# A change to a kernel

A Trainium2 kernel in Tile for eight cores. Each change is traced through the code before it is run; then its result is given, and at the end why.

## The inputs

From the reference program:

~~~python
kernel_name = 'mk_adj_resnorm_d4_adj_512_a36b6e'
~~~

The reference program's inputs, by name, type and shape, before any split over the cores:

~~~text
x: bfloat16 [2708, 512]
adj: bfloat16 [2708, 2708]
L1_gnn_W_sa: bfloat16 [512, 512]
L1_gnn_a_sa: bfloat16 [1, 1024]
L1_gnn_W_gcnb: bfloat16 [512, 512]
L1_gnn_b_gcnb: bfloat16 [512]
L1_gnn_Wa: bfloat16 [1, 1024]
L1_gnn_ba: bfloat16 [1]
L1_gnn_Wb: bfloat16 [1, 1024]
L1_gnn_bb: bfloat16 [1]
L2_gnn_weight: bfloat16 [4, 512, 512]
L3_gnn_W: bfloat16 [512, 512]
L3_gnn_b: bfloat16 [512]
~~~

## The kernel

This version passes the check below.

~~~python
import concourse.bass as bass
import concourse.tile as tile
from concourse import mybir
from concourse.expressions import smin
from concourse.libnrt import CoreAddress, get_dma_mask_from_physical, logical_to_physical_core_id
from concourse.masks import make_identity
BF = mybir.dt.bfloat16
F32 = mybir.dt.float32
AL = mybir.AluOpType
AF = mybir.ActivationFunctionType
ET = mybir.EngineType
GROUPS = [list(range(8))]
N = 2708
D = 512
NT = 22
R = 340
TG = ((0, 8), (8, 8), (16, 5))
MS = (128, 128, 84)
CO = (0, 128, 256)
TGF = (tuple(range(0, 8)), tuple(range(8, 16)), tuple(range(16, 22)))
WX = 514
def input_shard_spec():
    return {}
def kernel(tc, ins, outs):
    from contextlib import ExitStack
    with ExitStack() as st:
        st.enter_context(tc.manual_schedule(engines={ET.PE, ET.Activation, ET.DVE, ET.Pool}))
        body(tc, ins, outs, st, ExitStack)
def body(tc, ins, outs, st, ExitStack):
    nc = tc.nc
    x, adj, out = ins["x"], ins["adj"], outs[0]
    pe, act, dve, pool_e = nc.tensor, nc.scalar, nc.vector, nc.gpsimd
    big = st.enter_context(tc.sbuf_pool(name="big", bufs=1))
    wts = st.enter_context(tc.sbuf_pool(name="wts", bufs=1))
    mid = st.enter_context(tc.sbuf_pool(name="mid", bufs=1))
    tmp = st.enter_context(tc.sbuf_pool(name="tmp", bufs=2))
    sml = st.enter_context(tc.sbuf_pool(name="sml", bufs=4))
    ps = st.enter_context(tc.psum_pool(name="ps", bufs=1, reuse_waits="tile"))
    stx = ExitStack()
    stp = stx.enter_context(tc.sbuf_pool(name="stp", bufs=1))
    def cut(k):
        return CO[k], CO[k] + MS[k]
    def nnd_tile(name):
        return ps.tile([128, D], F32, name=name, tag="nnd", bufs=4)
    def w_tile(name):
        return ps.tile([128, D], F32, name=name, tag="w", bufs=2)
    def tr_tile(name):
        return ps.tile([128, 8, 128], BF, name=name, tag="tr", bufs=1)
    def sm_tile(name, n):
        return ps.tile([128, n], F32, name=name, tag="sm", bufs=1)
    rot = [0]
    def tr_any(name):
        i = rot[0] % 3
        rot[0] += 1
        if i == 0:
            return tr_tile(name)
        return ps.tile([128, 8, 128], BF, name=name, tag="w", bufs=2)
    def ev_act(o, i):
        act.activation(o, i, AF.Copy)
    def ev_dve(o, i):
        dve.tensor_copy(o, i)
    AT = big.tile([128, NT, R], BF, name="AT")
    MN = big.tile([128, NT, R], BF, name="MN")
    INC = big.tile([128, NT, R], BF, name="INC", tag="IE")
    X0 = big.tile([128, NT, D], BF, name="X0", tag="B0")
    SCR = big.tile([128, NT, D], BF, name="SCR", tag="B2")[:].rearrange("p t d -> p (t d)")
    An = [stp.tile([128, N], BF, name=f"An{k}") for k in range(3)]
    xo = [stp.tile([128, D], BF, name=f"xo{k}") for k in range(3)]
    NH = 11 * 128
    def load_X(eng, t0, t1):
        eng.dma_start(out=X0[:, t0:t1, :], in_=x[t0 * 128 : t1 * 128, :].rearrange("(t p) d -> p t d", p=128))
    load_X(nc.scalar, 0, 3)
    pid = nc.sync.partition_id()
    rows_main = adj[0:2688, :].rearrange("(t q l) c -> q t l c", q=8, l=16)
    xrows = x[0:2688, :].rearrange("(t q l) c -> q t l c", q=8, l=16)
    last0 = 2688 + smin(pid * 4, 16)
    def load_A(k, a, b):
        t0, n = TG[k]
        if k < 2:
            nc.sync.dma_start(out=An[k][:, a:b], in_=adj[bass.ds(pid * 128 + 1024 * k, 128), a:b])
            return
        nc.sync.dma_start(
            out=An[k][0 : 16 * n, a:b],
            in_=rows_main[bass.ds(pid, 1), t0 : t0 + n, :, a:b].rearrange("q t l c -> (q t) l c"),
        )
        if k == 2:
            nc.sync.dma_start(out=An[2][80:84, :], in_=adj[bass.ds(last0, 4), :])
    def load_xo(k):
        t0, n = TG[k]
        if k < 2:
            nc.sync.dma_start(out=xo[k][:], in_=x[bass.ds(pid * 128 + 1024 * k, 128), :])
            return
        nc.sync.dma_start(
            out=xo[k][0 : 16 * n, :],
            in_=xrows[bass.ds(pid, 1), t0 : t0 + n].rearrange("q t l c -> (q t) l c"),
        )
        if k == 2:
            nc.sync.dma_start(out=xo[2][80:84, :], in_=x[bass.ds(last0, 4), :])
    def w_dma(t, src):
        nc.sync.dma_start(out=t[:], in_=src.rearrange("(b p) o -> p b o", p=128))
    ident = wts.tile([128, 128], BF, name="ident")
    make_identity(nc, ident[:])
    pool_e.memset(AT[:, 21, :], 0.0)
    pool_e.memset(X0[:, 21, :], 0.0)
    ones = wts.tile([128, 128], BF, name="ones")
    dve.memset(ones[:], 1.0)
    mhalf = wts.tile([128, 2], F32, name="mhalf")
    dve.memset(mhalf[:, 0:1], -0.5)
    dve.memset(mhalf[:, 1:2], 0.5)
    warm = sml.tile([128, 1], F32, name="warm", bufs=1)
    act.activation(warm[:], mhalf[:, 0:1], AF.Exp)
    load_A(0, 0, NH)
    load_A(0, NH, N)
    load_A(1, 0, N)
    load_X(nc.sync, 3, 8)
    load_X(nc.sync, 8, 16)
    load_A(2, 0, N)
    load_X(nc.sync, 16, 21)
    nc.sync.dma_start(out=X0[0:20, 21, :], in_=x[2688:2708, :])
    load_xo(0)
    vaR = stp.tile([24, 128], BF, name="vaR")
    for i, nm in enumerate(("L1_gnn_a_sa", "L1_gnn_Wa", "L1_gnn_Wb")):
        nc.sync.dma_start(out=vaR[i * 8 : i * 8 + 8, :], in_=ins[nm][:, :].rearrange("o (b p) -> (o b) p", p=128))
    Wsa = wts.tile([128, 4, D], BF, name="Wsa")
    w_dma(Wsa, ins["L1_gnn_W_sa"][:, :])
    load_xo(1)
    load_xo(2)
    bab = wts.tile([128, 2], BF, name="bab")
    nc.sync.dma_start(out=bab[:, 0:1], in_=ins["L1_gnn_ba"][:].partition_broadcast(128))
    nc.sync.dma_start(out=bab[:, 1:2], in_=ins["L1_gnn_bb"][:].partition_broadcast(128))
    Wg = wts.tile([128, 4, D], BF, name="Wg")
    w_dma(Wg, ins["L1_gnn_W_gcnb"][:, :])
    bg = wts.tile([128, D], BF, name="bg")
    nc.sync.dma_start(out=bg[:], in_=ins["L1_gnn_b_gcnb"][:].partition_broadcast(128))
    wp0 = sm_tile("warmup", 512)
    for _ in range(34):
        pe.matmul(wp0[:, 0:128], ones[:], ones[:], start=True, stop=True)
    cnt, s_, sb, red, mg = [None] * 3, [None] * 3, [None] * 3, [None] * 3, {}
    def get_s(k, cm):
        M = MS[k]
        cnt[k] = cm
        s_[k] = sml.tile([128, 1], F32, name=f"s{k}", bufs=1)
        pool_e.tensor_tensor(s_[k][:M], cm[:M], mhalf[:M, 0:1], op=AL.pow)
    def cnt_dve(k):
        M = MS[k]
        ca = sml.tile([128, 1], F32, name="ca", bufs=1)
        cb = sml.tile([128, 1], F32, name="cb", bufs=1)
        dve.tensor_scalar(SCR[:M, 0:NH], An[k][:M, 0:NH], 0.0, None, op0=AL.is_gt, op1=AL.add, accum_out=ca[:M])
        dve.tensor_scalar(SCR[:M, NH:N], An[k][:M, NH:N], 0.0, None, op0=AL.is_gt, op1=AL.add, accum_out=cb[:M])
        cm = sml.tile([128, 1], F32, name=f"cnt{k}", bufs=1)
        dve.tensor_scalar(cm[:M], ca[:M], cb[:M], 1e-24, op0=AL.add, op1=AL.max)
        get_s(k, cm)
    def cnt_pe(k):
        M = MS[k]
        cp = sm_tile("cp", 1)
        for g in range(3):
            for i, t in enumerate(TGF[g]):
                pe.matmul(cp[:M, :], mg[k, g][:, i, :M], ones[:, 0:1], start=(t == 0), stop=(t == 21))
        cm = sml.tile([128, 1], F32, name=f"cnt{k}", bufs=1)
        dve.tensor_scalar(cm[:M], cp[:M, :], 1e-24, None, op0=AL.max)
        get_s(k, cm)
    def s_diag(k):
        M = MS[k]
        dg = tmp.tile([128, 128], BF, name="dg")
        dve.tensor_scalar(dg[:M, :M], ident[:M, :M], s_[k][:M], None, op0=AL.mult)
        return dg
    def s_bcast(k, dg):
        M = MS[k]
        sb_ps = sm_tile("sbps", 128)
        pe.matmul(sb_ps[:, :M], ones[:M, :], dg[:M, :M], start=True, stop=True)
        sb[k] = sml.tile([128, 128], BF, name=f"sb{k}", bufs=1)
        dve.tensor_copy(sb[k][:, :M], sb_ps[:, :M])
    def tr(k, g):
        M = MS[k]
        c0, c1 = cut(k)
        pt = tr_any("pt")
        for i, t in enumerate(TGF[g]):
            w = 20 if t == 21 else 128
            pe.transpose(pt[:w, i, :M], An[k][:M, t * 128 : t * 128 + w], ident[:M, :M])
        t0, n = TG[g]
        ev_act(AT[:, t0 : t0 + n, c0:c1], pt[:, :n, :M])
        if g == 2:
            ev_act(AT[0:20, 21, c0:c1], pt[:20, 5, :M])
    def mask(k, g):
        M = MS[k]
        c0, c1 = cut(k)
        t0, n = TGF[g][0], len(TGF[g])
        m = mg[k, g] = stp.tile([128, 8, 128], BF, name="mg", bufs=6)
        dve.tensor_scalar(m[:, :n, :M], AT[:, t0 : t0 + n, c0:c1], 0.0, None, op0=AL.is_gt)
    def muladd(k, g):
        M = MS[k]
        c0, c1 = cut(k)
        t0, n = TGF[g][0], len(TGF[g])
        m = mg[k, g]
        dve.tensor_tensor(m[:, :n, :M], m[:, :n, :M], sb[k][:, :M].unsqueeze(1).to_broadcast([128, n, M]), op=AL.mult)
        dve.tensor_tensor(INC[:, t0 : t0 + n, c0:c1], m[:, :n, :M], AT[:, t0 : t0 + n, c0:c1], op=AL.add)
    sa = [None] * 3
    def rowsum(k):
        M = MS[k]
        sa[k] = sml.tile([128, 1], F32, name=f"sa{k}", bufs=1)
        act.activation(SCR[:M, N : 2 * N], An[k][:M, :], AF.Copy, accum_out=sa[k][:M])
    def edge(k):
        M = MS[k]
        ed = sml.tile([128, 1], F32, name="ed")
        dve.scalar_tensor_tensor(ed[:M], cnt[k][:M], s_[k][:M], sa[k][:M], op0=AL.mult, op1=AL.add)
        red[k] = sml.tile([128, 1], F32, name=f"red{k}", bufs=1)
        dve.reciprocal(red[k][:M], ed[:M])
    y = [nnd_tile(f"y{k}") for k in range(3)]
    y2v = y[2][:].rearrange("p (a b) -> p a b", a=4)
    def l0(k, g, ts=None):
        c0, c1 = cut(k)
        M = MS[k]
        for t in ts or TGF[g]:
            if k < 2:
                pe.matmul(y[k][:M, :], INC[:, t, c0:c1], X0[:, t, :], start=(t == 0), stop=(t == 21))
            else:
                for d in range(4):
                    pe.matmul(y2v[:, d, :M], X0[:, t, d * 128 : d * 128 + 128], INC[:, t, c0:c1],
                              start=(t == 0 and d == 0), stop=(t == 21), skip_group_check=True)
    def ln_a(h, M):
        bs = sml.tile([128, 6], F32, name="bs")
        dve.bn_stats(bs[:M], h[:M])
        mv = sml.tile([128, 2], F32, name="mv")
        dve.bn_aggr(mv[:M], bs[:M])
        return mv
    def ln_b(mv, M, eps=1e-5):
        ve = sml.tile([128, 2], F32, name="ve")
        dve.tensor_scalar(ve[:M, 0:1], mv[:M, 1:2], eps, None, op0=AL.add)
        pool_e.tensor_tensor(ve[:M, 1:2], ve[:M, 0:1], mhalf[:M, 0:1], op=AL.pow)
        return ve
    def ln_c(h, mv, ve, M, outap):
        dve.tensor_scalar(outap, h[:M], mv[:M, 0:1], ve[:M, 1:2], op0=AL.subtract, op1=AL.mult)
    def layernorm(h, M, outap, eps=1e-5):
        mv = ln_a(h, M)
        ln_c(h, mv, ln_b(mv, M, eps), M, outap)
    def send(cc, sem, X, src, k, a, b, sa_=None):
        t0, n = TG[k]
        sa_ = a if sa_ is None else sa_
        if k < 2:
            return cc.remote_dma_broadcast_einops(
                X[:, t0 : t0 + n, a:b], src[:, sa_ : sa_ + b - a], remote_sem=sem, repeat="R p d -> S p R d")
        inc = cc.remote_dma_broadcast_einops(
            X[:, t0 : t0 + n, a:b], src[0 : 16 * n, sa_ : sa_ + b - a], remote_sem=sem,
            repeat="R (t l) d -> S (R l) t d", sizes={"t": n})
        if k == 2:
            inc += cc.remote_dma_broadcast_einops(
                X[0:32, 21, a:b], src[80:84, sa_ : sa_ + b - a], remote_sem=sem, repeat="R p d -> S (R p) d")
        return inc
    def recv(cc, sem, inc, X, k, a, b):
        t0, n = TG[k]
        acq = [X[:, t0 : t0 + n, a:b]]
        if k == 2:
            acq.append(X[0:32, 21, a:b])
        cc.wait_inc(sem, inc, acquire=acq)
    X1f = big.tile([128, NT, WX // 2], F32, name="X1", tag="B1")
    X1 = X1f[:].bitcast(BF)
    pool_e.memset(X1f[:, 21, :], 0.0)
    x1f = [mid.tile([128, WX // 2], F32, name=f"x1_{k}") for k in range(3)]
    x1 = [t[:].bitcast(BF) for t in x1f]
    x1T = [None] * 3
    slk = [None] * 3
    ucb = wts.tile([128, 8], BF, name="ucb")
    ulrep = wts.tile([128, 4, 128], BF, name="ulrep")
    slb = mid.tile([128, R], F32, name="slb")
    va = wts.tile([128, 24], BF, name="va")
    def transposed(src, k, name, evac):
        M = MS[k]
        pt = tr_tile("ptt")
        for b in range(4):
            pe.transpose(pt[:, b, :M], src[:M, b * 128 : b * 128 + 128], ident[:M, :M])
        dst = mid.tile([128, 4, 128], BF, name=name, tag=f"xT{k}", bufs=1)
        evac(dst[:, :, :M], pt[:, 0:4, :M])
        return dst
    def u_prep():
        ptv = tr_any("ptv")
        pe.transpose(ptv[:, 0, 0:24], vaR[:, :], ident[:24, :24])
        ev_act(va[:], ptv[:, 0, 0:24])
        WsaT = stp.tile([128, 4, D], BF, name="WsaT")
        for ob in range(4):
            pt = tr_any("ptw")
            for ib in range(4):
                pe.transpose(pt[:, ib, :], Wsa[:, ib, ob * 128 : ob * 128 + 128], ident[:])
            ev_act(WsaT[:, ob, :], pt[:, 0:4, :].rearrange("p a b -> p (a b)"))
        def fin():
            ucp = sm_tile("ucp", 8)
            for ib in range(4):
                for ob in range(4):
                    pe.matmul(ucp[:, ib : ib + 5 : 4], WsaT[:, ob, ib * 128 : ib * 128 + 128], va[:, ob : ob + 5 : 4],
                              start=(ob == 0), stop=(ob == 3))
            dve.tensor_copy(ucb[:], ucp[:])
            dve.tensor_copy(ulrep[:], ucb[:, 0:4].unsqueeze(2).to_broadcast([128, 4, 128]))
        return fin
    incs1 = [0] * 3
    slp = [None]
    def x1_tr(k):
        x1T[k] = transposed(x1[k], k, f"x1T{k}", ev_act)
    def x1_s(cc, k):
        M = MS[k]
        c0, c1 = cut(k)
        if slp[0] is None:
            slp[0] = w_tile("slp")
        sp = sm_tile("sp", 2)
        for d in range(4):
            pe.matmul(sp[:M, :], x1T[k][:, d, :M], ucb[:, d : d + 5 : 4], start=(d == 0), stop=(d == 3))
        dve.tensor_copy(x1f[k][:M, D // 2 : WX // 2], sp[:M, 1:2])
        slk[k] = sml.tile([128, 1], F32, name=f"slk{k}", bufs=1)
        dve.tensor_copy(slk[k][:M], sp[:M, 0:1])
        incs1[k] = send(cc, cc.sems[k], X1f, x1f[k], k, 0, WX // 2)
        for d in range(4):
            pe.matmul(slp[0][:, c0:c1], ulrep[:, d, :], x1T[k][:, d, :M], start=(d == 0), stop=(d == 3))
    with tc.collective(replica_groups=GROUPS, shared_outs=[X1f[:]], sems=3) as cc:
        cnt_dve(0)
        tr(0, 0)
        mask(0, 0)
        tr(0, 1)
        tr(0, 2)
        dg0 = s_diag(0)
        s_bcast(0, dg0)
        muladd(0, 0)
        for g in range(3):
            tr(1, g)
        l0(0, 0)
        mask(0, 1)
        muladd(0, 1)
        for g in range(3):
            mask(1, g)
        cnt_pe(1)
        rowsum(0)
        rowsum(1)
        mask(0, 2)
        muladd(0, 2)
        l0(0, 1, TGF[1][:4])
        dg1 = s_diag(1)
        s_bcast(1, dg1)
        muladd(1, 0)
        l0(0, 1, TGF[1][4:])
        for g in range(3):
            tr(2, g)
        rowsum(2)
        l0(1, 0)
        muladd(1, 1)
        for g in range(3):
            mask(2, g)
        cnt_pe(2)
        muladd(1, 2)
        l0(0, 2)
        ufin = u_prep()
        edge(0)
        h0 = tmp.tile([128, D], F32, name="h")
        dve.scalar_tensor_tensor(h0[:], y[0][:], red[0][:], xo[0][:], op0=AL.mult, op1=AL.add)
        dg2 = s_diag(2)
        s_bcast(2, dg2)
        mv0 = ln_a(h0, 128)
        ve0 = ln_b(mv0, 128)
        muladd(2, 0)
        ln_c(h0, mv0, ve0, 128, x1[0][:, 0:D])
        l0(1, 1)
        ufin()
        muladd(2, 1)
        l0(1, 2, TGF[2][:3])
        x1_tr(0)
        l0(1, 2, TGF[2][3:])
        x1_s(cc, 0)
        edge(1)
        h1 = tmp.tile([128, D], F32, name="h")
        dve.scalar_tensor_tensor(h1[:], y[1][:], red[1][:], xo[1][:], op0=AL.mult, op1=AL.add)
        muladd(2, 2)
        mv1 = ln_a(h1, 128)
        ve1 = ln_b(mv1, 128)
        edge(2)
        ln_c(h1, mv1, ve1, 128, x1[1][:, 0:D])
        l0(2, 0)
        l0(2, 1)
        l0(2, 2)
        x1_tr(1)
        psA = [nnd_tile("psA0")]
        def mm_a(g, d, ts=None):
            for t in ts or TGF[g]:
                pe.matmul(psA[d][:, :R], X1[:, t, d * 128 : d * 128 + 128], AT[:, t, :], start=(t == 0), stop=(t == 21))
        yT = tmp.tile([128, 4, 128], BF, name="yT", tag="plT")
        ev_act(yT[:, 0:2, : MS[2]], y2v[:, 0:2, : MS[2]])
        ev_dve(yT[:, 2:4, : MS[2]], y2v[:, 2:4, : MS[2]])
        psA += [nnd_tile(f"psA{d}") for d in range(1, 4)]
        recv(cc, cc.sems[0], incs1[0], X1f, 0, 0, WX // 2)
        mm_a(0, 0, TGF[0][:3])
        x1_s(cc, 1)
        pty = tr_tile("pty")
        M = MS[2]
        for d in range(4):
            pe.transpose(pty[:M, d, :], yT[:, d, :M], ident[:])
        h2 = tmp.tile([128, D], F32, name="h")
        dve.scalar_tensor_tensor(h2[:M], pty[:M, 0:4, :].rearrange("p a b -> p (a b)"), red[2][:M], xo[2][:M],
                                 op0=AL.mult, op1=AL.add)
        mv2 = ln_a(h2, M)
        ve2 = ln_b(mv2, M)
        def mask_nz(k):
            c0, c1 = cut(k)
            dve.tensor_scalar(MN[:, :, c0:c1], AT[:, :, c0:c1], 0.0, None, op0=AL.not_equal)
        mask_nz(0)
        ln_c(h2, mv2, ve2, M, x1[2][:M, 0:D])
        mask_nz(1)
        mm_a(0, 0, TGF[0][3:])
        mm_a(0, 1)
        mm_a(0, 2, TGF[0][:5])
        x1_tr(2)
        mm_a(0, 2, TGF[0][5:])
        mm_a(0, 3, TGF[0][:1])
        x1_s(cc, 2)
        dve.tensor_copy(slb[:], slp[0][:, :R])
        mm_a(0, 3, TGF[0][1:])
        for k in (1, 2):
            recv(cc, cc.sems[k], incs1[k], X1f, k, 0, WX // 2)
    stx.close()
    md2 = st.enter_context(tc.sbuf_pool(name="md2", bufs=1, reuse_waits="tile"))
    X2 = big.tile([128, NT, D], BF, name="X2", tag="B0")
    pool_e.memset(X2[:, 21, :], 0.0)
    P1 = big.tile([128, NT, D], BF, name="P1", tag="B2")
    pool_e.memset(P1[:, 21, :], 0.0)
    E = big.tile([128, NT, R], BF, name="E", tag="IE")
    nsr = wts.tile([128, 2, NT], F32, name="nsr")
    W2 = [md2.tile([128, 4, D], BF, name=f"W2_{i}") for i in range(4)]
    W3 = md2.tile([128, 4, D], BF, name="W3")
    b3 = md2.tile([128, D], BF, name="b3")
    lrs = {}
    def e_lr(u):
        lrs[u] = tmp.tile([128, 2, R], F32, name="lr", bufs=3)
        for i in range(2):
            t = 2 * u + i
            (pool_e if t % 3 == 2 else dve).tensor_scalar(
                lrs[u][:, i, :], slb[:], nsr[:, 0, t : t + 1], nsr[:, 1, t : t + 1], op0=AL.add, op1=AL.max)
        act.activation(E[:, 2 * u : 2 * u + 2, :], lrs[u][:], AF.Exp, scale=-0.99)
    def e_nsr(g):
        a, b = TGF[g][0], TGF[g][-1] + 1
        dve.tensor_scalar(nsr[:, 0, a:b], X1f[:, a:b, D // 2], 100.0 / 99.0, None, op0=AL.mult)
        dve.tensor_scalar(nsr[:, 1, a:b], X1f[:, a:b, D // 2], 1.0 / 99.0, None, op0=AL.mult)
    for d in range(4):
        mm_a(1, d)
    for d in range(4):
        mm_a(2, d)
    AxT = mid.tile([128, 4, R], BF, name="AxT")
    NU = NT // 2
    for u in range(NU + 1):
        if u < NU:
            for g in range(3):
                if 2 * u == TGF[g][0]:
                    e_nsr(g)
                    if g == 2:
                        for w in W2 + [W3]:
                            dve.memset(w[0:1, 0, 0:1], 0.0)
                        dve.memset(b3[0:1, 0:1], 0.0)
            e_lr(u)
            if u == 0:
                mask_nz(2)
        if u == NU:
            ev_act(AxT[:, 1, :], psA[1][:, :R])
        if u >= 1:
            a, b = 2 * u - 2, 2 * u
            dve.tensor_tensor(E[:, a:b, :], E[:, a:b, :], MN[:, a:b, :], op=AL.mult)
        if u == NU - 1:
            ev_dve(AxT[:, 0, :], psA[0][:, :R])
    ev_dve(AxT[:, 2, :], psA[2][:, :R])
    ev_act(AxT[:, 3, :], psA[3][:, :R])
    ES = P1[:, 0:8, :].rearrange("p t d -> p (t d)")[:, 0 : 11 * R].rearrange("p (t r) -> p t r", r=R)
    def esum_tree():
        dve.tensor_tensor(ES[:, 0:11, :], E[:, 0:11, :], E[:, 11:22, :], op=AL.add)
        dve.tensor_tensor(ES[:, 0:5, :], ES[:, 0:5, :], ES[:, 6:11, :], op=AL.add)
        dve.tensor_tensor(ES[:, 0:3, :], ES[:, 0:3, :], ES[:, 3:6, :], op=AL.add)
    for i in range(4):
        w_dma(W2[i], ins["L2_gnn_weight"][i])
    w_dma(W3, ins["L3_gnn_W"][:, :])
    nc.sync.dma_start(out=b3[:], in_=ins["L3_gnn_b"][:].partition_broadcast(128))
    esum_tree()
    x2 = [mid.tile([128, D], BF, name=f"x2_{k}", tag=f"xr{k}", bufs=2) for k in range(3)]
    psE, smb, xb, att, ra, eps_, ExT = {}, {}, {}, {}, {}, {}, {}
    def mm_e(k, d, ts=range(22)):
        c0, c1 = cut(k)
        if k not in psE:
            psE[k] = nnd_tile(f"psE{k}")
        pv = psE[k][:].rearrange("p (a b) -> p a b", a=4)
        for t in ts:
            pe.matmul(pv[:, d, : MS[k]], X1[:, t, d * 128 : d * 128 + 128], E[:, t, c0:c1], start=(t == 0), stop=(t == 21))
    def mm_esum(k):
        M = MS[k]
        c0, c1 = cut(k)
        smb[k] = sm_tile("smb", 1)
        for t in range(3):
            pe.matmul(smb[k][:M, :], ES[:, t, c0:c1], ones[:, 0:1], start=(t == 0), stop=(t == 2))
        eps_[k] = sml.tile([128, 1], F32, name="eps")
        act.activation(eps_[k][:M], slk[k][:M], AF.Exp, scale=0.01)
        pv = psE[k][:].rearrange("p (a b) -> p a b", a=4)
        ExT[k] = tmp.tile([128, 4, 128], BF, name="ExT", tag="plT")
        ev_act(ExT[k][:, 0:2, :M], pv[:, 0:2, :M])
        ev_dve(ExT[k][:, 2:4, :M], pv[:, 2:4, :M])
        ra[k] = sml.tile([128, 2], F32, name="ra")
        dve.scalar_tensor_tensor(ra[k][:M, 0:1], eps_[k][:M], 1e-5, smb[k][:M, :], op0=AL.mult, op1=AL.add)
        dve.reciprocal(ra[k][:M, 1:2], ra[k][:M, 0:1])
        dve.tensor_tensor(ra[k][:M, 0:1], ra[k][:M, 1:2], att[k][:M, 0:1], op=AL.mult)
    sma = [None]
    def mm_att(k):
        M = MS[k]
        c0, c1 = cut(k)
        if sma[0] is None:
            sma[0] = sm_tile("sma", 6)
        sm = sma[0][:M, 2 * k : 2 * k + 2]
        n = 0
        for d in range(4):
            for lhs, off in ((AxT[:, d, c0:c1], 8 + d), (x1T[k][:, d, :M], 12 + d)):
                pe.matmul(sm, lhs, va[:, off : off + 9 : 8], start=(n == 0), stop=(n == 7))
                n += 1
    def att_fin(k):
        M = MS[k]
        sm = sma[0][:M, 2 * k : 2 * k + 2]
        zab = sml.tile([128, 2], F32, name="zab")
        dve.tensor_tensor(zab[:M], sm, bab[:M], op=AL.add)
        act.activation(zab[:M], zab[:M], AF.Tanh, scale=0.5)
        att[k] = sml.tile([128, 2], F32, name="att")
        dve.tensor_scalar(att[k][:M], zab[:M], 0.5, 0.5, op0=AL.mult, op1=AL.add)
    def mm_wb(k):
        M = MS[k]
        c0, c1 = cut(k)
        wb = w_tile("wb")
        for d in range(4):
            pe.matmul(wb[:M, :], AxT[:, d, c0:c1], Wg[:, d, :], start=(d == 0), stop=(d == 3))
        xb[k] = md2.tile([128, D], F32, name=f"xb{k}", tag=f"acc{k}")
        dve.tensor_tensor(xb[k][:M], wb[:M], bg[:M], op=AL.add)
        act.activation(xb[k][:M], xb[k][:M], AF.Copy, scale=att[k][:M, 1:2])
    incs2 = [0] * 3
    def fin1(cc, k):
        M = MS[k]
        wa = w_tile("wa")
        for d in range(4):
            pe.matmul(wa[:M, :], ExT[k][:, d, :M], Wsa[:, d, :], start=(d == 0), stop=(d == 3))
        z = tmp.tile([128, D], F32, name="z")
        dve.scalar_tensor_tensor(z[:M], wa[:M], ra[k][:M, 0:1], xb[k][:M], op0=AL.mult, op1=AL.add)
        act.activation(z[:M], z[:M], AF.Tanh, scale=0.5)
        h = tmp.tile([128, D], F32, name="h")
        dve.scalar_tensor_tensor(h[:M], z[:M], 0.5, x1[k][:M, 0:D], op0=AL.mult, op1=AL.add)
        layernorm(h, M, x2[k][:M])
    x2T = [None] * 3
    def x2_tr(k):
        x2T[k] = transposed(x2[k], k, f"x2T{k}", ev_act)
    def wmm(w, k, lhs, W, first, last):
        M = MS[k]
        for d in range(4):
            pe.matmul(w[:M, :], lhs(d), W[:, d, :], start=(first and d == 0), stop=(last and d == 3))
    def tm(T, k):
        return lambda d: T[:, d, : MS[k]]
    def row_tile(k, name):
        return md2.tile([128, D], BF, name=f"{name}{k}", tag=f"r{k}", bufs=2)
    def row_evac(k, name, src):
        M = MS[k]
        r = row_tile(k, name)
        ev_act(r[:M], src[:M])
        return r
    def q3(cc, k):
        w = w_tile("q3")
        wmm(w, k, tm(x2T[k], k), W2[3], True, True)
        incs2[k] = send(cc, cc.sems[k], X2, row_evac(k, "q3", w), k, 0, D)
        recv(cc, cc.sems[k], incs2[k], X2, k, 0, D)
    def st_w(S, name, W, k):
        S[k] = nnd_tile(f"{name}{k}")
        if k < 2:
            wmm(S[k], k, tm(x2T[k], k), W, True, False)
            return
        v = S[k][:].rearrange("p (a b) -> p a b", a=4)
        for o in range(4):
            for d in range(4):
                pe.matmul(v[:, o, : MS[k]], W[:, d, o * 128 : o * 128 + 128], x2T[k][:, d, : MS[k]],
                          start=(o == 0 and d == 0), stop=False, skip_group_check=True)
    def st_a(S, X, k, ts, first=False, last=True):
        M = MS[k]
        c0, c1 = cut(k)
        if k < 2:
            for t in ts:
                pe.matmul(S[k][:M, :], AT[:, t, c0:c1], X[:, t, :], start=(first and t == ts[0]), stop=(last and t == 21))
            return
        v = S[k][:].rearrange("p (a b) -> p a b", a=4)
        for t in ts:
            for o in range(4):
                pe.matmul(v[:, o, :M], X[:, t, o * 128 : o * 128 + 128], AT[:, t, c0:c1],
                          start=(first and o == 0 and t == ts[0]), stop=(last and t == 21), skip_group_check=True)
    def t2_evac(S, split=False):
        M = MS[2]
        v = S[2][:].rearrange("p (a b) -> p a b", a=4)
        T = tmp.tile([128, 4, 128], BF, name="T2", tag="plT")
        if split:
            ev_act(T[:, 0:2, :M], v[:, 0:2, :M])
            ev_dve(T[:, 2:4, :M], v[:, 2:4, :M])
        else:
            ev_act(T[:, :, :M], v[:, :, :M])
        return T
    def t2_rows(T):
        M = MS[2]
        pt = tr_tile("t2r")
        for d in range(4):
            pe.transpose(pt[:M, d, :], T[:, d, :M], ident[:])
        return pt[:, 0:4, :].rearrange("p a b -> p (a b)")
    DTt = []
    degs = [wts.tile([128, 3], F32, name=f"deg{k}") for k in range(3)]
    def deg_tree():
        DT = big.tile([128, NT, R], BF, name="DT", tag="IE")
        DTt.append(DT)
        dve.tensor_tensor(DT[:, 0:11, :], MN[:, 0:11, :], MN[:, 11:22, :], op=AL.add)
        n = 11
        while n > 1:
            h_ = n // 2
            dve.tensor_tensor(DT[:, 0:h_, :], DT[:, 0:h_, :], DT[:, n - h_ : n, :], op=AL.add)
            n -= h_
    def deg_fin():
        dp = sm_tile("dp", 3)
        for k in range(3):
            M = MS[k]
            c0, c1 = cut(k)
            pe.matmul(dp[:M, k : k + 1], DTt[0][:, 0, c0:c1], ones[:, 0:1], start=True, stop=True)
        for k in range(3):
            M = MS[k]
            dk = degs[k]
            dve.tensor_scalar(dk[:M, 0:1], dp[:M, k : k + 1], 1.0, None, op0=AL.max)
            dve.tensor_scalar(dk[:M, 1:2], dk[:M, 0:1], 1.0, None, op0=AL.add)
            dve.scalar_tensor_tensor(dk[:M, 2:3], dk[:M, 0:1], 1e-5, dk[:M, 0:1], op0=AL.mult, op1=AL.mult)
    G0, G1, G2 = TGF
    r2, r1, s3 = {}, {}, {}
    with tc.collective(replica_groups=GROUPS, shared_outs=[X2[:]], sems=3) as cc:
        mm_e(0, 0, range(14))
        for k in range(3):
            mm_att(k)
        for k in range(3):
            att_fin(k)
        mm_wb(0)
        mm_wb(1)
        mm_e(0, 0, range(14, 22))
        mm_wb(2)
        for d in (1, 2, 3):
            mm_e(0, d)
        mm_esum(0)
        mm_e(1, 0)
        fin1(cc, 0)
        for d in (1, 2, 3):
            mm_e(1, d)
        mm_esum(1)
        mm_e(2, 0, range(12))
        x2_tr(0)
        mm_e(2, 0, range(12, 22))
        mm_e(2, 1, range(6))
        q3(cc, 0)
        fin1(cc, 1)
        mm_e(2, 1, range(6, 22))
        for d in (2, 3):
            mm_e(2, d)
        mm_esum(2)
        st_w(r2, "r2", W2[2], 0)
        x2_tr(1)
        fin1(cc, 2)
        q3(cc, 1)
        st_w(r2, "r2", W2[2], 1)
        st_a(r2, X2, 0, G0)
        st_a(r2, X2, 1, G0[:4])
        x2_tr(2)
        st_a(r2, X2, 1, G0[4:])
        q3(cc, 2)
        st_a(r2, X2, 0, G1[:3])
    P2 = big.tile([128, NT, D], BF, name="P2", tag="B1")
    pool_e.memset(P2[:, 21, :], 0.0)
    def finish_rows(cc, k, name, S, X):
        return send(cc, cc.sems[k], X, row_evac(k, name, S[k]), k, 0, D)
    def finish_t2(cc, name, T, X):
        inc = send(cc, cc.sems[2], X, row_evac(2, name, t2_rows(T)), 2, 0, D)
        recv(cc, cc.sems[2], inc, X, 2, 0, D)
    with tc.collective(replica_groups=GROUPS, shared_outs=[P1[:]], sems=3) as cc:
        st_a(r2, X2, 0, G1[3:])
        st_a(r2, X2, 1, G1)
        st_w(r2, "r2", W2[2], 2)
        st_a(r2, X2, 2, G0)
        deg_tree()
        st_a(r2, X2, 0, G2)
        recv(cc, cc.sems[0], finish_rows(cc, 0, "r2", r2, P1), P1, 0, 0, D)
        st_a(r2, X2, 1, G2)
        recv(cc, cc.sems[1], finish_rows(cc, 1, "r2", r2, P1), P1, 1, 0, D)
        st_a(r2, X2, 2, G1)
        st_a(r2, X2, 2, G2)
        T = t2_evac(r2)
        st_w(r1, "r1", W2[1], 0)
        finish_t2(cc, "r2", T, P1)
    X3 = big.tile([128, NT, D], BF, name="X3", tag="B0")
    pool_e.memset(X3[:, 21, :], 0.0)
    with tc.collective(replica_groups=GROUPS, shared_outs=[P2[:]], sems=3) as cc:
        st_a(r1, P1, 0, G0)
        deg_fin()
        st_w(r1, "r1", W2[1], 1)
        st_w(r1, "r1", W2[1], 2)
        st_a(r1, P1, 0, G1)
        st_a(r1, P1, 1, G0)
        st_a(r1, P1, 0, G2)
        recv(cc, cc.sems[0], finish_rows(cc, 0, "r1", r1, P2), P2, 0, 0, D)
        st_a(r1, P1, 1, G1)
        st_a(r1, P1, 1, G2)
        recv(cc, cc.sems[1], finish_rows(cc, 1, "r1", r1, P2), P2, 1, 0, D)
        st_a(r1, P1, 2, range(22))
        T = t2_evac(r1)
        st_w(s3, "s3", W2[0], 0)
        finish_t2(cc, "r1", T, P2)
    x3 = [mid.tile([128, D], BF, name=f"x3_{k}", tag=f"xr{k}", bufs=2) for k in range(3)]
    x3T, dx3, sk, dbk, l3 = [None] * 3, [None] * 3, [None] * 3, [None] * 3, {}
    def x3_ln(k, rows):
        M = MS[k]
        h = tmp.tile([128, D], F32, name="h")
        dve.tensor_tensor(h[:M], rows[:M], x2[k][:M], op=AL.add)
        layernorm(h, M, x3[k][:M])
        dx3[k] = md2.tile([128, D], F32, name=f"dx3{k}", tag=f"acc{k}")
    def x3_tr(k):
        x3T[k] = transposed(x3[k], k, f"x3T{k}", ev_act)
    def z_mm(cc, k):
        M = MS[k]
        w = w_tile("z3")
        wmm(w, k, tm(x3T[k], k), W3, True, True)
        z = row_evac(k, "z3", w)
        inc = send(cc, cc.sems[k], X3, z, k, 0, D)
        recv(cc, cc.sems[k], inc, X3, k, 0, D)
        sk[k] = row_tile(k, "sk")
        dve.scalar_tensor_tensor(sk[k][:M], w[:M], degs[k][:M, 1:2], dbk[k][:M], op0=AL.mult, op1=AL.add)
        act.activation(dx3[k][:M], x3[k][:M], AF.Copy, scale=degs[k][:M, 0:1])
    with tc.collective(replica_groups=GROUPS, shared_outs=[X3[:]], sems=3) as cc:
        for k in range(3):
            dbk[k] = md2.tile([128, D], BF, name=f"db{k}")
            dve.tensor_scalar(dbk[k][: MS[k]], b3[: MS[k]], degs[k][: MS[k], 0:1], None, op0=AL.mult)
        st_a(s3, P2, 0, G0)
        st_w(s3, "s3", W2[0], 1)
        st_w(s3, "s3", W2[0], 2)
        st_a(s3, P2, 0, G1)
        st_a(s3, P2, 1, G0)
        st_a(s3, P2, 0, G2)
        x3_ln(0, s3[0])
        st_a(s3, P2, 1, G1)
        st_a(s3, P2, 1, G2)
        x3_ln(1, s3[1])
        x3_tr(0)
        st_a(s3, P2, 2, G0[:4])
        z_mm(cc, 0)
        st_a(s3, P2, 2, G0[4:])
        st_a(s3, P2, 2, G1)
        x3_tr(1)
        st_a(s3, P2, 2, G2)
        T = t2_evac(s3)
        l3[0] = nnd_tile("l3_0")
        st_a(l3, X3, 0, G0[:3], first=True)
        x3_ln(2, t2_rows(T))
        z_mm(cc, 1)
        st_a(l3, X3, 0, G0[3:])
        l3[1] = nnd_tile("l3_1")
        st_a(l3, X3, 1, G0[:4], first=True)
        x3_tr(2)
        st_a(l3, X3, 1, G0[4:])
        z_mm(cc, 2)
    OUT = big.tile([128, NT, D], BF, name="OUT", tag="B2")
    xf = [mid.tile([128, D], BF, name=f"xf{k}", tag=f"xr{k}", bufs=2) for k in range(3)]
    def l3_self(k):
        M = MS[k]
        if k < 2:
            pe.matmul(l3[k][:M, :], ident[:M, :M], sk[k][:M, :], start=False, stop=True)
            return
        v = l3[k][:].rearrange("p (a b) -> p a b", a=4)
        for d in range(4):
            pe.matmul(v[:, d, :M], sk[k][:M, d * 128 : d * 128 + 128], ident[:M, :M], start=False, stop=True,
                      skip_group_check=True)
    with tc.collective(replica_groups=GROUPS, shared_outs=[OUT[:]], sems=3) as cc:
        incs4 = [0] * 3
        def l3_out(k, rows):
            M = MS[k]
            h = tmp.tile([128, D], F32, name="h")
            dve.scalar_tensor_tensor(h[:M], rows[:M], 0.0, dx3[k][:M], op0=AL.max, op1=AL.add)
            layernorm(h, M, xf[k][:M], eps=degs[k][:M, 2:3])
            t0, n = TG[k]
            if k < 2:
                acq = [OUT[:, t0 + k : t0 + n, :]]
            else:
                acq = [OUT[16:128, t0 : t0 + n, :], OUT[4:32, 21, :]]
            for arm in tc.SwitchCoreId([ET.Pool], n=128):
                rank = arm.logical % 8
                first = arm.logical - rank
                phys0 = logical_to_physical_core_id(first, arm.node_id_4)
                dst = CoreAddress.from_physical(phys0)
                if k < 2:
                    parts = [(OUT[:, t0 + rank, :], xf[k][:, :])]
                else:
                    parts = [(OUT[16 * rank : 16 * rank + 16, t0 + i, :], xf[k][16 * i : 16 * i + 16, :]) for i in range(n)]
                    parts.append((OUT[4 * rank : 4 * rank + 4, 21, :], xf[k][80:84, :]))
                if k == 0 or rank > 0:
                    for d_, s_ap in parts:
                        cc.remote_dma(d_, s_ap, remote_sem=cc.sems[k], pid=dst.pnc, routing_id=dst.rid,
                                      dma_engine_mask=get_dma_mask_from_physical(arm.pa.phys, phys0))
                if rank == 0:
                    inc = 0
                    for r in range(0 if k == 0 else 1, 8):
                        ph = logical_to_physical_core_id(first + r, arm.node_id_4)
                        inc += get_dma_mask_from_physical(ph, phys0).bit_count() * len(parts)
                    cc.wait_inc(cc.sems[k], inc, acquire=acq)
        st_a(l3, X3, 0, G1)
        st_a(l3, X3, 1, G1)
        st_a(l3, X3, 0, G2, last=False)
        l3_self(0)
        l3_out(0, l3[0])
        st_a(l3, X3, 1, G2, last=False)
        l3_self(1)
        l3_out(1, l3[1])
        l3[2] = nnd_tile("l3_2")
        st_a(l3, X3, 2, range(22), first=True, last=False)
        l3_self(2)
        T = t2_evac(l3, True)
        l3_out(2, t2_rows(T))
    with tc.If(pid == 0):
        for k in range(3):
            t0, n = TG[k]
            if k < 2:
                if k == 1:
                    nc.sync.dma_start(out=out[t0 * 128 : t0 * 128 + 128, :], in_=xf[k][:])
                nc.sync.dma_start(out=out[(t0 + k) * 128 : (t0 + n) * 128, :].rearrange("(t p) d -> p t d", p=128),
                                  in_=OUT[:, t0 + k : t0 + n, :])
            else:
                main = out[t0 * 128 : (t0 + n) * 128, :].rearrange("(t p) d -> t p d", p=128)
                nc.sync.dma_start(out=main[:, 0:16, :], in_=xf[k][0 : 16 * n, :])
                nc.sync.dma_start(out=out[2688:2692, :], in_=xf[k][80:84, :])
                nc.sync.dma_start(out=out[2692:2708, :], in_=OUT[4:20, 21, :])
                nc.sync.dma_start(out=main[:, 16:128, :].rearrange("t p d -> p t d"), in_=OUT[16:128, t0 : t0 + n, :])
~~~

## The check

Each version is built for the chip and then run in the instruction-level simulator with its race detector on. The run must end, and the outputs must be finite and agree with the reference within bounds. A version can fail by a data race, a semaphore race, a deadlock, NaN or inf, wrong values, a read of memory that it has not written, or a refusal by the build. The simulator fills memory that was never written with NaN and refuses most reads of bytes that still belong to an earlier tile. Tile gives a tile its slot at its first write; tiles of one tag take their slots in the order in which the code first writes them, while other ready work may be reordered; a deadlock over slots is found when the kernel is built.

## Change 1, to the kernel above

~~~diff
--- before.py
+++ after.py
@@ -417,59 +417,46 @@
     P1 = big.tile([128, NT, D], BF, name="P1", tag="B2")
     pool_e.memset(P1[:, 21, :], 0.0)
     E = big.tile([128, NT, R], BF, name="E", tag="IE")
-    nsr = wts.tile([128, 2, NT], F32, name="nsr")
+    nsr = wts.tile([128, NT], F32, name="nsr")
     W2 = [md2.tile([128, 4, D], BF, name=f"W2_{i}") for i in range(4)]
     W3 = md2.tile([128, 4, D], BF, name="W3")
     b3 = md2.tile([128, D], BF, name="b3")
     lrs = {}
-    def e_lr(u):
-        lrs[u] = tmp.tile([128, 2, R], F32, name="lr", bufs=3)
-        for i in range(2):
-            t = 2 * u + i
-            (pool_e if t % 3 == 2 else dve).tensor_scalar(
-                lrs[u][:, i, :], slb[:], nsr[:, 0, t : t + 1], nsr[:, 1, t : t + 1], op0=AL.add, op1=AL.max)
-        act.activation(E[:, 2 * u : 2 * u + 2, :], lrs[u][:], AF.Exp, scale=-0.99)
+    def e_lr(t):
+        lrs[t] = tmp.tile([128, R], F32, name="lr", bufs=4)
+        (pool_e if t % 3 == 2 else dve).tensor_scalar(lrs[t][:], slb[:], X1f[:, t, D // 2 : WX // 2], 0.0, op0=AL.add, op1=AL.max)
+        act.activation(E[:, t, :], lrs[t][:], AF.Exp, scale=-0.99, bias=nsr[:, t : t + 1])
     def e_nsr(g):
         a, b = TGF[g][0], TGF[g][-1] + 1
-        dve.tensor_scalar(nsr[:, 0, a:b], X1f[:, a:b, D // 2], 100.0 / 99.0, None, op0=AL.mult)
-        dve.tensor_scalar(nsr[:, 1, a:b], X1f[:, a:b, D // 2], 1.0 / 99.0, None, op0=AL.mult)
+        dve.tensor_scalar(nsr[:, a:b], X1f[:, a:b, D // 2], -0.01, None, op0=AL.mult)
     for d in range(4):
         mm_a(1, d)
     for d in range(4):
         mm_a(2, d)
     AxT = mid.tile([128, 4, R], BF, name="AxT")
-    NU = NT // 2
-    for u in range(NU + 1):
-        if u < NU:
+    for t in range(NT + 2):
+        if t < NT:
             for g in range(3):
-                if 2 * u == TGF[g][0]:
+                if t == TGF[g][0]:
                     e_nsr(g)
                     if g == 2:
                         for w in W2 + [W3]:
                             dve.memset(w[0:1, 0, 0:1], 0.0)
                         dve.memset(b3[0:1, 0:1], 0.0)
-            e_lr(u)
-            if u == 0:
+            e_lr(t)
+            if t == 1:
                 mask_nz(2)
-        if u == NU:
-            ev_act(AxT[:, 1, :], psA[1][:, :R])
-        if u >= 1:
-            a, b = 2 * u - 2, 2 * u
-            dve.tensor_tensor(E[:, a:b, :], E[:, a:b, :], MN[:, a:b, :], op=AL.mult)
-        if u == NU - 1:
-            ev_dve(AxT[:, 0, :], psA[0][:, :R])
-    ev_dve(AxT[:, 2, :], psA[2][:, :R])
-    ev_act(AxT[:, 3, :], psA[3][:, :R])
+        if t >= 2:
+            dve.tensor_tensor(E[:, t - 2, :], E[:, t - 2, :], MN[:, t - 2, :], op=AL.mult)
+        if t in (15, 18):
+            ev_dve(AxT[:, 2 * (t // 18), :], psA[2 * (t // 18)][:, :R])
+        if t in (16, 19):
+            ev_act(AxT[:, 1 + 2 * (t // 19), :], psA[1 + 2 * (t // 19)][:, :R])
     ES = P1[:, 0:8, :].rearrange("p t d -> p (t d)")[:, 0 : 11 * R].rearrange("p (t r) -> p t r", r=R)
     def esum_tree():
         dve.tensor_tensor(ES[:, 0:11, :], E[:, 0:11, :], E[:, 11:22, :], op=AL.add)
         dve.tensor_tensor(ES[:, 0:5, :], ES[:, 0:5, :], ES[:, 6:11, :], op=AL.add)
         dve.tensor_tensor(ES[:, 0:3, :], ES[:, 0:3, :], ES[:, 3:6, :], op=AL.add)
-    for i in range(4):
-        w_dma(W2[i], ins["L2_gnn_weight"][i])
-    w_dma(W3, ins["L3_gnn_W"][:, :])
-    nc.sync.dma_start(out=b3[:], in_=ins["L3_gnn_b"][:].partition_broadcast(128))
-    esum_tree()
     x2 = [mid.tile([128, D], BF, name=f"x2_{k}", tag=f"xr{k}", bufs=2) for k in range(3)]
     psE, smb, xb, att, ra, eps_, ExT = {}, {}, {}, {}, {}, {}, {}
     def mm_e(k, d, ts=range(22)):
@@ -630,6 +617,7 @@
         mm_wb(1)
         mm_e(0, 0, range(14, 22))
         mm_wb(2)
+        esum_tree()
         for d in (1, 2, 3):
             mm_e(0, d)
         mm_esum(0)
@@ -654,11 +642,10 @@
         q3(cc, 1)
         st_w(r2, "r2", W2[2], 1)
         st_a(r2, X2, 0, G0)
-        st_a(r2, X2, 1, G0[:4])
+        st_a(r2, X2, 1, G0)
         x2_tr(2)
-        st_a(r2, X2, 1, G0[4:])
+        st_a(r2, X2, 0, G1[:3])
         q3(cc, 2)
-        st_a(r2, X2, 0, G1[:3])
     P2 = big.tile([128, NT, D], BF, name="P2", tag="B1")
     pool_e.memset(P2[:, 21, :], 0.0)
     def finish_rows(cc, k, name, S, X):
@@ -709,10 +696,15 @@
         dx3[k] = md2.tile([128, D], F32, name=f"dx3{k}", tag=f"acc{k}")
     def x3_tr(k):
         x3T[k] = transposed(x3[k], k, f"x3T{k}", ev_act)
-    def z_mm(cc, k):
-        M = MS[k]
-        w = w_tile("z3")
-        wmm(w, k, tm(x3T[k], k), W3, True, True)
+    zw = {}
+    def z_mm(k, ds):
+        if k not in zw:
+            zw[k] = w_tile("z3")
+        for d in ds:
+            pe.matmul(zw[k][: MS[k], :], x3T[k][:, d, : MS[k]], W3[:, d, :], start=(d == 0), stop=(d == 3))
+    def z_fin(cc, k):
+        M = MS[k]
+        w = zw[k]
         z = row_evac(k, "z3", w)
         inc = send(cc, cc.sems[k], X3, z, k, 0, D)
         recv(cc, cc.sems[k], inc, X3, k, 0, D)
@@ -731,26 +723,31 @@
         st_a(s3, P2, 0, G2)
         x3_ln(0, s3[0])
         st_a(s3, P2, 1, G1)
-        st_a(s3, P2, 1, G2)
+        st_a(s3, P2, 1, G2[:4])
+        x3_tr(0)
+        st_a(s3, P2, 1, G2[4:])
         x3_ln(1, s3[1])
-        x3_tr(0)
-        st_a(s3, P2, 2, G0[:4])
-        z_mm(cc, 0)
-        st_a(s3, P2, 2, G0[4:])
+        st_a(s3, P2, 2, G0[:2])
+        z_mm(0, range(4))
+        z_fin(cc, 0)
+        st_a(s3, P2, 2, G0[2:])
         st_a(s3, P2, 2, G1)
         x3_tr(1)
-        st_a(s3, P2, 2, G2)
-        T = t2_evac(s3)
+        st_a(s3, P2, 2, G2[:4])
+        z_mm(1, (0, 1))
+        st_a(s3, P2, 2, G2[4:])
+        T = t2_evac(s3, True)
+        z_mm(1, (2, 3))
+        x3_ln(2, t2_rows(T))
+        z_fin(cc, 1)
         l3[0] = nnd_tile("l3_0")
-        st_a(l3, X3, 0, G0[:3], first=True)
-        x3_ln(2, t2_rows(T))
-        z_mm(cc, 1)
-        st_a(l3, X3, 0, G0[3:])
+        st_a(l3, X3, 0, G0, first=True)
         l3[1] = nnd_tile("l3_1")
-        st_a(l3, X3, 1, G0[:4], first=True)
+        st_a(l3, X3, 1, G0[:5], first=True)
         x3_tr(2)
-        st_a(l3, X3, 1, G0[4:])
-        z_mm(cc, 2)
+        st_a(l3, X3, 1, G0[5:])
+        z_mm(2, range(4))
+        z_fin(cc, 2)
     OUT = big.tile([128, NT, D], BF, name="OUT", tag="B2")
     xf = [mid.tile([128, D], BF, name=f"xf{k}", tag=f"xr{k}", bufs=2) for k in range(3)]
     def l3_self(k):
~~~

### Trace

1. The diff, hunk by hunk.
   - Hunk 1: `nsr` becomes `[128, NT]`. `e_lr` goes from two tiles to one, with tag `lr` at 4 bufs of `[128, R]`. The exp gains a bias. The loop runs 24 trips and the `AxT` evacuations move. Six weight loads (`W2[0..3]`, `W3`, `b3`) and one `esum_tree()` call leave.
   - Hunk 2: `esum_tree()` appears after `mm_wb(2)` (DVE, `ES` in `P1`, `E`).
   - Hunk 3: `st_a(r2, X2, 1, G0)` is whole, and `st_a(r2, X2, 0, G1[:3])` moves before `q3(cc, 2)`.
   - Hunk 4: `z_mm` is split into `z_mm(k, ds)` and `z_fin`, with `zw` holding tag `w` tiles.
   - Hunk 5: the order in the X3 collective changes (`x3_tr(0)`, `z_mm`, `z_fin`, `l3` matmuls), and `t2_evac` uses split.

2. Is the exponent still the same? The old form is `-0.99 * max(slb + s*100/99, s/99)`. Taking out s/99 gives `-0.01*s - 0.99*max(slb + s, 0)`. The new code computes `max(slb + X1f[:, t, 256:257], 0)` and exp with scale -0.99 and bias `nsr = -0.01*s`. The two agree. `D // 2 : WX // 2` is 256:257, a `[128, 1]` F32 pointer scalar in SBUF, legal on DVE and GpSimd. The Trainium skill's ScalarE page gives activation as func(scale * in + bias) with a per-partition pointer bias, which this is.

3. Who writes that scalar before the read? `X1f` column 256 travels in `send(..., 0, WX // 2)`, and `recv` acquires it for every group. `X1f[:, 21, :]` is also memset, so partitions 32 to 127 of tile 21 hold zero. `e_nsr(g)` runs at t = 0, 8, 16 and covers 0:8, 8:16, 16:22, each before its `e_lr(t)`. Written in time.

4. Loop trips.
   - t=0: `e_nsr(0)`, `e_lr(0)`.
   - t=1: `e_lr(1)`, `mask_nz(2)`.
   - t=2: `e_lr(2)` on GpSimd, then E[0] times MN[0]; all three column cuts of MN are written by then.
   - t=15: `2 * (15 // 18)` = 0. t=16: index 1. t=18: index 2. t=19: `1 + 2 * 1` = 3. All four `AxT` slices are written.
   - t=23: multiply of E[21].
   
   `lr` rotation: lr[4] takes a slot after exp 0 on ACT, which waits only for lr[0] and `nsr`. The ACT evacuation at t=16 waits for `mm_a(2, 1)` on PE, which needs X1f and AT and nothing from this loop. No cycle. The buffer shrinks from 3*2720 = 8160 to 4*1360 = 5440 bytes per partition, before padding.

5. Does the moved `esum_tree()` still precede its reader? `mm_esum(0)` reads `ES[:, t, c0:c1]` after the call in program order, and the multiplies of all 22 E tiles precede it on DVE. `mm_e` reads E only. `deg_tree`, which takes tag `IE` next, comes later. Closed.

6. The removed loads. These lines leave:
   `w_dma(W2[i], ins["L2_gnn_weight"][i])`, `w_dma(W3, ins["L3_gnn_W"][:, :])` and `nc.sync.dma_start(out=b3[:], ...)`.
   Is each one written under that name elsewhere? The only remaining writes are `dve.memset(w[0:1, 0, 0:1], 0.0)` and `dve.memset(b3[0:1, 0:1], 0.0)`, one element each. Among the added lines of all five hunks there is no `w_dma` call and no `dma_start`. The early `w_dma` calls in the unchanged code fill `Wsa` and `Wg` only. The hunk offsets add up: -13, then +1 to -12, then -1 to -13 at line 709 to 696, so no unprinted hunk between these places changes the line count.

7. Who reads these tiles? `q3(cc, 0)` runs `wmm(w, k, tm(x2T[k], k), W2[3], True, True)`, whose first matmul reads `W[:, 0, :]`: 128 partitions by 512 elements. Of those 65,536 elements exactly one, partition 0 element 0, has been written. The d=1..3 slices have had no write at all. `st_w(r2, "r2", W2[2], 0)`, `W2[1]`, `W2[0]`, `W3` in `z_mm` and `b3` in `dbk` follow the same way.

8. What lies in those bytes? `md2` opens after `stx.close()`, so it may land where `stp` held `An`, `mg` and others, or on space never written. Either case is a read of bytes that the tile's own name never wrote: still an earlier tile's, or the NaN fill. No engine order can fill them, since no writer exists.

9. Does something fail sooner, such as a slot cycle at build? Tag `w`: `zw[0]` is first written at `z_mm(0, range(4))`, and `zw[1]` before `z_fin(cc, 1)`; each is freed by the `sk` read of its `z_fin`, with two slots, and `zw[2]` follows `z_fin(cc, 0)`. Tag `tr` has one slot: `x3_tr(0)`, `x3_tr(1)`, `t2r`, `x3_tr(2)`, each drained by ACT or DVE before the next, with no PE work between that the drain needs. Tag `nnd`: s3_0 to s3_2 and l3_0 fill four slots; l3_1 takes that of s3_0, read out in `x3_ln(0)`. `x3T[0]` reuses `xT0` after all three `st_w` calls on s3. Closes.

10. Could the interleaved `zw[1]` group be disturbed by s3 matmuls between d=1 and d=2? `zw[1]` and `s3[2]` are separate live PSUM tiles of 2 KiB, so separate banks. The Trainium skill's PSUM page confines the first matmul's clearing to its own bank. Undisturbed.

11. Cross-core order: `st_a(r2, X2, 0, G1[:3])` before `q3(cc, 2)` needs chunk 1 from every core, and each core sends that in `q3(cc, 1)` earlier. `z_fin(cc, 0)` precedes the l3 matmuls that need chunk 0. No mutual wait appears.

12. Weighing. The arithmetic rewrite, loop, slots and reordering hold. The missing loads are certain on every schedule, and the first meeting is `W2[3]` in `q3(cc, 0)`. NaN could follow from the same read, but the unwritten read itself is met first. The forecast is a read of memory not written under that tile.

Verdict before the run: it reads memory that it has not written, or goes out of bounds (chance of passing: 3 in 100).

### Result

The version read memory that it had not written, or went out of bounds.

~~~text
concourse.bass_interp.WorkerFailure: Worker process crashed during simulation: 1 (exit code 1), 2 (exit code 1), 3 (exit code 1), 4 (exit code 1), 5 (exit code 1), 6 (exit code 1), 7 (exit code 1), 8 (exit code 1)
Worker 1 raised RuntimeError: Attempt to read data for sbuf tensor W2_3_776 (id: 93) accessed memory that's potentially conflicting with
- An2_124 (line 67, id: 13)
(The other workers' errors are in this exception's `raised`, and on stderr.)
~~~

## Trying a fix

Steps 6 to 8 found this fault. `W2_3_776` (id 93) is the `W2[3]` that `q3(cc, 0)` reads, and the conflicting `An2_124` (id 13) is a closed `stp` tile. The repair must supply the six removed loads, after the slot-claiming memsets, leaving `esum_tree()` moved.

~~~diff
--- before.py
+++ after.py
@@ -458,4 +458,8 @@
         dve.tensor_tensor(ES[:, 0:5, :], ES[:, 0:5, :], ES[:, 6:11, :], op=AL.add)
         dve.tensor_tensor(ES[:, 0:3, :], ES[:, 0:3, :], ES[:, 3:6, :], op=AL.add)
+    for i in range(4):
+        w_dma(W2[i], ins["L2_gnn_weight"][i])
+    w_dma(W3, ins["L3_gnn_W"][:, :])
+    nc.sync.dma_start(out=b3[:], in_=ins["L3_gnn_b"][:].partition_broadcast(128))
     x2 = [mid.tile([128, D], BF, name=f"x2_{k}", tag=f"xr{k}", bufs=2) for k in range(3)]
     psE, smb, xb, att, ra, eps_, ExT = {}, {}, {}, {}, {}, {}, {}
~~~

All four `W2` tiles, `W3` and `b3` are again written whole before their first readers, as in the passing kernel. No tile or pool byte is added. The remaining risk lies in what the crash hid, such as the split `z_mm` groups and the reordered X2 and X3 collectives. Their slots and sends close when traced through the code, so a pass is expected. Chance of passing: 91 in 100.

The patched version passed the check.

The run confirms that the four restored lines cure the fault: all six transfers fill their tiles before the first readers. It says nothing of hardware, as the patched version was not run on a chip. The patch adds no ordering beyond what the original loads had, and gives up no part of the rewrite; `esum_tree()` stays at its later place. The code shows no other tile left unfilled in this way.

## Why change 1 failed

The rule comes from the stated check: most reads of bytes that still belong to an earlier tile are refused, and the message shows that this one was. A one-element memset gives a tile its slot but fills only that element. Before the change, the `w_dma` loop and the `W3` and `b3` transfers, which come after the memsets, wrote the whole of each tile.

A chip would be harmed too: nothing ever fetches these weights, so the matmuls would multiply by whatever those bytes held before (not run).

The trace in hindsight. The forecast was right. Steps 6 and 7 decided it, and both hold. Step 8 left open whether the bytes were an earlier tile's or never written; the message shows that some of the bytes of `W2[3]` still belonged to the earlier tile `An2`.

Step 4 is false where it has exp 0 wait only for `lr[0]` and `nsr`: exp 0 is the first write of `E`, which shares the one slot of tag `IE` with `INC`, so it also waits for the `l0` matmuls that read `INC`. Those come earlier in the code, so the conclusion that there is no cycle stands. Step 5's statement that `mm_e` reads `E` only leaves out `X1`, which does not bear on `ES`.

The patched version keeps the bias rewrite, the loop, the moved `esum_tree()` and the `zw` split, and it passed, which bears out the conclusions of steps 2 to 5 and 9 to 11 for the simulator.

To carry over. When a diff moves a block that mixes loads with a call, match every deleted line to a new place; a tile whose only remaining write is a one-element memset holds a slot but no data beyond that element.
